# A change to a kernel

A Trainium2 kernel in Tile for eight cores. Each change is traced through the code before it is run; then its result is given, and at the end why.

## The inputs

From the reference program:

~~~python
kernel_name = 'mk_prb_d1_jaxref_r4_a9d5df'
~~~

The reference program's inputs, by name, type and shape, before any split over the cores:

~~~text
L0_attn_x: bfloat16 [8, 512, 256]
L0_attn_ln1_g: bfloat16 [256]
L0_attn_ln1_b: bfloat16 [256]
L0_attn_ln2_g: bfloat16 [256]
L0_attn_ln2_b: bfloat16 [256]
L0_attn_att_time_mix: bfloat16 [1, 1, 256]
L0_attn_att_combined_mix: bfloat16 [1, 1, 256]
L0_attn_time_decay: bfloat16 [256]
L0_attn_time_first: bfloat16 [256]
L0_attn_Wk: bfloat16 [256, 256]
L0_attn_Wv: bfloat16 [256, 256]
L0_attn_Wr: bfloat16 [256, 256]
L0_attn_Wo: bfloat16 [256, 256]
L0_attn_ffn_time_mix: bfloat16 [1, 1, 256]
L0_attn_ffn_combined_mix: bfloat16 [1, 1, 256]
L0_attn_Fk: bfloat16 [1024, 256]
L0_attn_Fv: bfloat16 [256, 1024]
L0_attn_Fr: bfloat16 [256, 256]
L0_ffn_norm_weight: bfloat16 [256]
L0_ffn_router_weight: bfloat16 [16, 256]
L0_ffn_router_bias: bfloat16 [16]
L0_ffn_fc1_weight: bfloat16 [16, 1024, 256]
L0_ffn_fc1_bias: bfloat16 [16, 1024]
L0_ffn_fc2_weight: bfloat16 [16, 256, 1024]
L0_ffn_fc2_bias: bfloat16 [16, 256]
~~~

## The kernel

This version passes the check below. Parts that the changes do not touch are left out, as marked.

~~~python
import numpy as np
import concourse.bass as bass
from concourse import mybir
BF = mybir.dt.bfloat16
F32 = mybir.dt.float32
I32 = mybir.dt.int32
U32 = mybir.dt.uint32
A = mybir.AluOpType
AF = mybir.ActivationFunctionType
AX = mybir.AxisListType
RG = [list(range(8))]
EPS = 1e-5
ROUNDS = 6
MESH = ("core_a", "core_b", "hbm")
def input_shard_spec():
    return {
# ... lines 17 to 19 left out
        "L0_ffn_fc2_weight": (MESH, None, None),
        "L0_ffn_fc2_bias": (MESH, None),
    }
def kernel(tc, ins, outs):
# ... lines 24 to 30 stand in the diff
            return pp.tile([128, 1024], BF, name="tp")
        def ps_sm():
            return pp.tile([128, 512], F32, name="sm")
        def ps_tk():
            return pp.tile([128, 512], F32, name="tk")
        def ps_mm():
            return pp.tile([128, 512], F32, name="mm")
# ... lines 38 to 50 stand in the diff
        NV = len(vnames)
        vrow = cp.tile([NV, 256], BF, name="vrow")
# ... lines 53 to 66 stand in the diff
        for e in range(2):
# ... lines 68 to 155 stand in the diff
            V.bn_stats(st[:, i, :], x[:, i, :])
        for i in range(4):
            V.bn_aggr(mv[:, i, :], st[:, i, :])
        vv = wp.tile([128, 4], F32, name="vv")
        V.tensor_scalar(out=vv[:], in0=mv[:, :, 1], scalar1=1.0 + EPS, scalar2=EPS * EPS, op0=A.mult, op1=A.add)
        s = wp.tile([128, 4], F32, name="s")
        G.tensor_tensor(out=s[:], in0=vv[:], in1=mhalf[:], op=A.pow)
        wp16 = wp.tile([16, 256], F32, name="wp16")
        V.tensor_tensor(out=wp16[:], in0=rw[:], in1=nw16[:], op=A.mult)
        sq = wp.tile([16, 256], F32, name="sq")
        ss = wp.tile([16, 1], F32, name="ss")
        S_.activation(sq[:], wp16[:], AF.Square, accum_out=ss[:])
# ... lines 168 to 174 stand in the diff
            T.transpose(wtp[:, k * 16:(k + 1) * 16], wp16[:, k * 128:(k + 1) * 128], idf[0:16, 0:16])
        whl = wp.tile([128, 2, 2, 16], BF, name="whl")
        wtv = wtp[:, 0:32].rearrange("p (k e) -> p k e", k=2)
        V.tensor_copy(whl[:, :, 0, :], wtv)
        V.tensor_tensor(out=whl[:, :, 1, :], in0=wtv, in1=whl[:, :, 0, :], op=A.subtract)
# ... lines 180 to 195 left out
        L = wp.tile([128, 4, 16], F32, name="L")
        mW = wp.tile([128, 4, 16], F32, name="mW")
        def b4(ap):
            return ap.unsqueeze(2).broadcast_to([128, 4, 16])
        def b16(ap):
            return ap.unsqueeze(1).broadcast_to([128, 4, 16])
# ... lines 202 to 208 stand in the diff
        V.tensor_copy(lt[:, 0:512], ltp[0:16, :])
        lr = wp.tile([16, 514], F32, name="lr")
        with tc.collective(replica_groups=RG, shared_outs=[lr[:]], sems=1) as cc:
            (rv,) = cc.sems
            inc = cc.remote_dma_broadcast_einops(lr[:], lt[:], remote_sem=rv, rearrange="R (S e) f -> S (R e) f")
# ... lines 214 to 284 stand in the diff
        inc_t = wp.tile([128, 64], F32, name="inc_t")
        V.tensor_tensor_scan(out=inc_t[:], data0=d0[:], data1=wpp[:, 64:128], initial=0.0, op0=A.mult, op1=A.add)
        exc = wp.tile([128, 2, 8, 4], F32, name="exc")
        exf = exc[:].rearrange("p e r i -> p (e r i)")
        V.tensor_tensor(out=exf, in0=inc_t[:], in1=wpp[:, 64:128], op=A.subtract)
        pos = wp.tile([128, 64], F32, name="pos")
# ... lines 291 to 362 stand in the diff
        T.transpose(vtp[:, 32:48], b1row[:], idb[0:16, 0:16])
        vc = cp.tile([128, 48], F32, name="vc")
        for k in range(2):
            V.tensor_copy(vc[:, k * 16:k * 16 + NV], vtp[:, k * 16:k * 16 + NV])
        V.tensor_copy(vc[:, 32:48], vtp[:, 32:48])
        def vec(n, k):
            return vc[:, k * 16 + n:k * 16 + n + 1]
        c1 = cp.tile([128, 2, 2], F32, name="c1")
        for blk, (tmi, cmi) in enumerate([(2, 3), (8, 9)]):
# ... lines 372 to 380 left out
        def transpose_w(name, nat, nb, nk, scale=None, eng=None):
            o = wp.tile([128, nk, nb * 128], BF, name=name)
            blocks = [(k, b) for k in range(nk) for b in range(nb)]
            for c0 in range(0, len(blocks), 8):
                tp = ps_tp()
                part = blocks[c0:c0 + 8]
                for n, (k, b) in enumerate(part):
                    T.transpose(tp[:, n * 128:(n + 1) * 128], nat[:, b, k * 128:(k + 1) * 128], idb[:])
                of = o[:].rearrange("p k c -> p (k c)")[:, c0 * 128:(c0 + len(part)) * 128]
                src = tp[:, 0:len(part) * 128]
                if scale is None:
                    if eng == "v":
                        V.tensor_copy(of, src)
                    else:
                        S_.copy(of, src)
                elif isinstance(scale, float):
                    S_.activation(of, src, AF.Copy, scale=scale)
                else:
# ... lines 399 to 431 stand in the diff
        V.memset(Ai[:, :, 0:1], 0.0)
        V.memset(Bi[:, :, 0:1], 0.0)
# ... lines 434 to 441 stand in the diff
            vp = ps_mm()
            for k in range(2):
                T.matmul(vp[:], wvT[:, k, m * 128:(m + 1) * 128], xm[:, k, :], start=k == 0, stop=k == 1)
            V.tensor_tensor(out=kv[:, m, :], in0=vp[:], in1=kk[:, m, :], op=A.mult)
            rpz = ps_mm()
            for k in range(2):
                T.matmul(rpz[:], wrT[:, k, m * 128:(m + 1) * 128], xm[:, k, :], start=k == 0, stop=k == 1)
            S_.activation(th[:, m, :], rpz[:], AF.Tanh, scale=0.5)
            V.tensor_tensor_scan(out=Bi[:, m, 1:513], data0=ed[:, m:m + 1].broadcast_to([128, 512]), data1=kk[:, m, :],
                                 initial=0.0, op0=A.mult, op1=A.add)
# ... lines 452 to 464 stand in the diff
        mv2 = wp.tile([128, 4, 2], F32, name="mv2")
# ... lines 466 to 468 left out
        for h in range(2):
            op = ps_mm()
            for i2 in range(2):
                i = 2 * h + i2
                reg = op[:, i2 * 256:(i2 + 1) * 256]
# ... lines 474 to 480 stand in the diff
            hs = slice(2 * h, 2 * h + 2)
            V.tensor_scalar(out=vv2[:, hs], in0=mv2[:, hs, 1], scalar1=EPS, scalar2=None, op0=A.add)
            G.tensor_tensor(out=s2[:, hs], in0=vv2[:, hs], in1=mhalf[:, hs], op=A.pow)
            V.scalar_tensor_tensor(out=ns2[:, hs], in0=mv2[:, hs, 0], scalar=-1.0, in1=s2[:, hs], op0=A.mult, op1=A.mult)
# ... lines 485 to 490 stand in the diff
                T.transpose(ztp2[:, k * 512 + i * 128:k * 512 + (i + 1) * 128], z2[:, i, k * 128:(k + 1) * 128], idb[:])
        X3 = wp.tile([128, 2, 514], BF, name="X3")
        V.memset(X3[:, :, 0:1], 0.0)
# ... lines 494 to 501 stand in the diff
            for k in range(2):
                T.matmul(fp[:], fkT[:, k, f * 128:(f + 1) * 128], xm2[:, k, :], start=k == 0, stop=k == 1)
# ... lines 504 to 511 stand in the diff
            rp2 = ps_mm()
            for i2 in range(2):
                i = 2 * h + i2
                for k in range(2):
                    T.matmul(rp2[:, i2 * 256:(i2 + 1) * 256], xm2[:, k, i * 128:(i + 1) * 128], frT[:, k, :], start=k == 0, stop=k == 1)
            S_.activation(th2[:, 2 * h:2 * h + 2, :].rearrange("p a f -> p (a f)"), rp2[:], AF.Tanh, scale=0.5)
            vp2 = ps_mm()
            for i2 in range(2):
                i = 2 * h + i2
                for f in range(8):
                    T.matmul(vp2[:, i2 * 256:(i2 + 1) * 256], k2[:, f, i * 128:(i + 1) * 128], fvT[:, f, :], start=f == 0, stop=f == 7)
# ... lines 523 to 592 stand in the diff
            for i2 in range(2):
                i = 2 * h + i2
                reg = ap_[:, i2 * 256:(i2 + 1) * 256]
                for n in range(8):
                    T.matmul(reg, ST[:, i, n, :], yr[:, n % 4, n // 4, :], start=n == 0, stop=False)
# ... lines 598 to 604 left out
        with tc.collective(replica_groups=RG, shared_outs=[fa[:]], sems=1) as cc:
            (rv,) = cc.sems
            inc = cc.remote_dma_broadcast_einops(fa[:], fin[:], remote_sem=rv, repeat="R p i f -> S p R i f")
            cc.wait_inc(rv, inc, acquire=[fa[:]])
        for r in range(8):
            eng = [SY, S_][r % 2]
            eng.dma_start(out=out[r].rearrange("(i p) f -> p i f", p=128), in_=fa[:, r])
~~~

## The check

Each version is built for the chip and then run in the instruction-level simulator with its race detector on. The run must end, and the outputs must be finite and agree with the reference within bounds. A version can fail by a data race, a semaphore race, a deadlock, NaN or inf, wrong values, a read of memory that it has not written, or a refusal by the build. The simulator fills memory that was never written with NaN and refuses most reads of bytes that still belong to an earlier tile. Tile gives a tile its slot at its first write; tiles of one tag take their slots in the order in which the code first writes them, while other ready work may be reordered; a deadlock over slots is found when the kernel is built.

## Change 1, to the kernel above

~~~diff
--- before.py
+++ after.py
@@ -24,7 +24,6 @@
     nc = tc.nc
     out = outs[0]
     V, S_, G, T, SY = nc.vector, nc.scalar, nc.gpsimd, nc.tensor, nc.sync
-    zall = nc.dram_tensor("zall", [4096, 256], BF)
     with tc.sbuf_pool(name="cst", bufs=1) as cp, tc.sbuf_pool(name="wk", bufs=1) as wp, \
             tc.sbuf_pool(name="rot", bufs=2) as rp, tc.psum_pool(name="ps", bufs=2) as pp:
         def ps_tp():
@@ -38,13 +37,16 @@
         x = wp.tile([128, 4, 256], BF, name="x")
         SY.dma_start(out=x[:], in_=ins["L0_attn_x"][0].rearrange("(i p) f -> p i f", p=128))
         rw = cp.tile([16, 256], BF, name="rw")
-        SY.dma_start(out=rw[:], in_=ins["L0_ffn_router_weight"][:, :])
+        S_.dma_start(out=rw[:], in_=ins["L0_ffn_router_weight"][:, :])
         nw16 = cp.tile([16, 256], BF, name="nw16")
-        SY.dma_start(out=nw16[:], in_=ins["L0_ffn_norm_weight"][:].unsqueeze(0).broadcast_to([16, 256]))
-        rb = cp.tile([128, 16], BF, name="rb")
-        SY.dma_start(out=rb[:], in_=ins["L0_ffn_router_bias"][:].unsqueeze(0).broadcast_to([128, 16]))
-        rbc = cp.tile([16, 1], BF, name="rbc")
-        SY.dma_start(out=rbc[:], in_=ins["L0_ffn_router_bias"][:].unsqueeze(1))
+        S_.dma_start(out=nw16[:], in_=ins["L0_ffn_norm_weight"][:].unsqueeze(0).broadcast_to([16, 256]))
+        def load_w(name, nb, cols, src):
+            t = wp.tile([128, nb, cols], BF, name=name)
+            SY.dma_start(out=t[:], in_=src.rearrange("(b p) f -> p b f", p=128))
+            return t
+        wk_n = load_w("wk_n", 2, 256, ins["L0_attn_Wk"][:, :])
+        wv_n = load_w("wv_n", 2, 256, ins["L0_attn_Wv"][:, :])
+        wr_n = load_w("wr_n", 2, 256, ins["L0_attn_Wr"][:, :])
         vnames = ["L0_attn_ln1_g", "L0_attn_ln1_b", "L0_attn_att_time_mix", "L0_attn_att_combined_mix",
                   "L0_attn_time_decay", "L0_attn_time_first", "L0_attn_ln2_g", "L0_attn_ln2_b",
                   "L0_attn_ffn_time_mix", "L0_attn_ffn_combined_mix", "L0_ffn_norm_weight"]
@@ -53,14 +55,7 @@
         for n, nm in enumerate(vnames):
             a = ins[nm]
             a = a[0] if len(a.shape) == 3 else a[:].unsqueeze(0)
-            SY.dma_start(out=vrow[n:n + 1, :], in_=a)
-        def load_w(name, nb, cols, src):
-            t = wp.tile([128, nb, cols], BF, name=name)
-            SY.dma_start(out=t[:], in_=src.rearrange("(b p) f -> p b f", p=128))
-            return t
-        wk_n = load_w("wk_n", 2, 256, ins["L0_attn_Wk"][:, :])
-        wv_n = load_w("wv_n", 2, 256, ins["L0_attn_Wv"][:, :])
-        wr_n = load_w("wr_n", 2, 256, ins["L0_attn_Wr"][:, :])
+            [S_, SY][n % 2].dma_start(out=vrow[n:n + 1, :], in_=a)
         wnat = wp.tile([128, 4, 2048], BF, name="wnat", tag="big16")
         f1_n = [wnat[:, e].rearrange("p (b f) -> p b f", b=8) for e in range(2)]
         f2_n = [wnat[:, 2 + e].rearrange("p (b f) -> p b f", b=2) for e in range(2)]
@@ -68,88 +63,29 @@
             SY.dma_start(out=f1_n[e], in_=ins["L0_ffn_fc1_weight"][e].rearrange("(b p) f -> p b f", p=128))
         b1row = cp.tile([16, 128], BF, name="b1row")
         SY.dma_start(out=b1row[:], in_=ins["L0_ffn_fc1_bias"][:, :].rearrange("e (b p) -> (e b) p", p=128))
-        b2row = [cp.tile([1, 256], BF, name=f"b2row{e}") for e in range(2)]
         for e in range(2):
-            SY.dma_start(out=b2row[e][:], in_=ins["L0_ffn_fc2_bias"][e:e + 1, :])
+            SY.dma_start(out=f2_n[e], in_=ins["L0_ffn_fc2_weight"][e].rearrange("(b p) f -> p b f", p=128))
         wo_n = load_w("wo_n", 2, 256, ins["L0_attn_Wo"][:, :])
         fk_n = load_w("fk_n", 8, 256, ins["L0_attn_Fk"][:, :])
         fr_n = load_w("fr_n", 2, 256, ins["L0_attn_Fr"][:, :])
-        for e in range(2):
-            SY.dma_start(out=f2_n[e], in_=ins["L0_ffn_fc2_weight"][e].rearrange("(b p) f -> p b f", p=128))
         fv_n = load_w("fv_n", 2, 1024, ins["L0_attn_Fv"][:, :])
+        b2row = cp.tile([1, 2, 256], BF, name="b2row")
+        SY.dma_start(out=b2row[:], in_=ins["L0_ffn_fc2_bias"][:, :].unsqueeze(0))
+        rb = cp.tile([128, 16], BF, name="rb")
+        SY.dma_start(out=rb[:], in_=ins["L0_ffn_router_bias"][:].unsqueeze(0).broadcast_to([128, 16]))
         idf = cp.tile([128, 128], F32, name="idf")
-        G.memset(idf[:], 1.0)
+        V.memset(idf[:], 1.0)
         G.affine_select(idf[:], idf[:], pattern=[[-1, 128]], compare_op=A.is_equal, fill=0.0, base=0, channel_multiplier=1)
         idb = cp.tile([128, 128], BF, name="idb")
         V.tensor_copy(idb[:], idf[:])
+        mhalf = cp.tile([128, 4], F32, name="mhalf")
+        V.memset(mhalf[:], -0.5)
+        phalf = cp.tile([16, 1], F32, name="phalf")
+        V.memset(phalf[:], 0.5)
         onesb = cp.tile([128, 128], BF, name="onesb")
         V.memset(onesb[:], 1.0)
         onesf = cp.tile([128, 128], F32, name="onesf")
         V.memset(onesf[:], 1.0)
-        mhalf = cp.tile([128, 4], F32, name="mhalf")
-        V.memset(mhalf[:], -0.5)
-        phalf = cp.tile([16, 1], F32, name="phalf")
-        V.memset(phalf[:], 0.5)
-        tri = cp.tile([128, 128], BF, name="tri")
-        G.affine_select(tri[:], onesb[:], pattern=[[1, 128]], compare_op=A.is_ge, fill=0.0, base=0, channel_multiplier=-1)
-        pidx = cp.tile([128, 1], I32, name="pidx")
-        G.iota(pidx[:], pattern=[[0, 1]], base=0, channel_multiplier=1)
-        pcol = cp.tile([128, 1], F32, name="pcol")
-        V.tensor_copy(pcol[:], pidx[:])
-        jint = cp.tile([128, 1], I32, name="jint")
-        V.tensor_scalar(out=jint[:], in0=pidx[:], scalar1=15, scalar2=None, op0=A.bitwise_and)
-        jcol = cp.tile([128, 1], F32, name="jcol")
-        V.tensor_copy(jcol[:], jint[:])
-        i16 = cp.tile([128, 16], I32, name="i16")
-        G.iota(i16[:], pattern=[[1, 16]], base=0, channel_multiplier=0)
-        f16 = cp.tile([128, 16], F32, name="f16")
-        V.tensor_copy(f16[:], i16[:])
-        jm = cp.tile([128, 16], F32, name="jm")
-        V.tensor_scalar(out=jm[:], in0=f16[:], scalar1=jcol[:], scalar2=None, op0=A.is_equal)
-        jmh = cp.tile([128, 16], F32, name="jmh")
-        V.tensor_scalar(out=jmh[:], in0=jm[:], scalar1=-0.5, scalar2=None, op0=A.mult)
-        eb = cp.tile([128, 128], F32, name="eb")
-        V.memset(eb[:], 0.0)
-        V.memset(eb[0:64, 0:64], 1.0)
-        V.memset(eb[64:128, 64:128], 1.0)
-        e2 = cp.tile([128, 2], F32, name="e2")
-        V.memset(e2[:], 0.0)
-        V.memset(e2[0:1, 0:1], 1.0)
-        V.memset(e2[64:65, 1:2], 1.0)
-        rsel = []
-        for h in range(2):
-            t = cp.tile([16, 2, 4, 16], F32, name=f"rsel{h}")
-            V.memset(t[:], 1.0)
-            G.affine_select(t[:], t[:], pattern=[[-1, 2], [-4, 4], [0, 16]], compare_op=A.is_equal, fill=0.0,
-                            base=-2 * h, channel_multiplier=1)
-            rsel.append(t)
-        i512 = rp.tile([128, 512], I32, name="i512", tag="itmp", bufs=1)
-        G.iota(i512[:], pattern=[[1, 512]], base=0, channel_multiplier=0)
-        f512 = cp.tile([128, 512], F32, name="f512")
-        V.tensor_copy(f512[:], i512[:])
-        i1664 = rp.tile([128, 16, 64], I32, name="i1664", tag="itmp", bufs=1)
-        G.iota(i1664[:], pattern=[[1, 16], [0, 64]], base=0, channel_multiplier=0)
-        oh_io = cp.tile([128, 16, 64], BF, name="oh_io")
-        G.tensor_copy(oh_io[:], i1664[:])
-        i1664 = rp.tile([128, 16, 64], I32, name="i1664b", tag="itmp", bufs=1)
-        G.iota(i1664[:], pattern=[[0, 16], [0, 2], [1, 32]], base=0, channel_multiplier=0)
-        ck_io = cp.tile([128, 16, 64], BF, name="ck_io")
-        G.tensor_copy(ck_io[:], i1664[:])
-        isl = rp.tile([128, 64, 8], I32, name="isl", tag="itmp", bufs=1)
-        G.iota(isl[:], pattern=[[1, 64], [0, 8]], base=1, channel_multiplier=0)
-        sl_io = cp.tile([128, 64, 8], BF, name="sl_io")
-        G.tensor_copy(sl_io[:], isl[:])
-        eq = []
-        for e in range(2):
-            for half in range(2):
-                t = cp.tile([32, 8, 16], BF, name=f"eq{e}{half}")
-                V.memset(t[:], 1.0)
-                G.affine_select(t[:], t[:], pattern=[[-2, 8], [0, 16]], compare_op=A.is_equal, fill=0.0,
-                                base=-16 * half - e, channel_multiplier=1)
-                eq.append(t)
-        d0 = cp.tile([128, 64], F32, name="d0")
-        V.memset(d0[:], 1.0)
-        V.memset(d0[:, 32:33], 0.0)
         st = wp.tile([128, 4, 6], F32, name="st")
         mv = wp.tile([128, 4, 2], F32, name="mv")
         for i in range(4):
@@ -168,7 +104,7 @@
         bnd = wp.tile([16, 1], F32, name="bnd")
         G.tensor_tensor(out=bnd[:], in0=ss[:], in1=phalf[:], op=A.pow)
         lt = wp.tile([16, 514], F32, name="lt")
-        V.scalar_tensor_tensor(out=lt[:, 512:513], in0=bnd[:], scalar=-16.16, in1=rbc[:], op0=A.mult, op1=A.add)
+        V.tensor_scalar(out=lt[:, 512:513], in0=bnd[:], scalar1=-16.16, scalar2=None, op0=A.mult)
         V.tensor_scalar(out=lt[:, 513:514], in0=bnd[:], scalar1=32.32 / 16.0, scalar2=None, op0=A.mult)
         wtp = ps_sm()
         for k in range(2):
@@ -202,7 +138,6 @@
         V.tensor_tensor(out=mW[:], in0=b4(mv[:, :, 0]), in1=b16(sumw[:]), op=A.mult)
         V.tensor_tensor(out=L[:], in0=lgp[:, 0:64].rearrange("p (i e) -> p i e", i=4), in1=mW[:], op=A.subtract)
         V.tensor_tensor(out=L[:], in0=L[:], in1=b4(s[:]), op=A.mult)
-        V.tensor_tensor(out=L[:], in0=L[:], in1=b16(rb[:]), op=A.add)
         ltp = ps_sm()
         for i in range(4):
             T.transpose(ltp[0:16, i * 128:(i + 1) * 128], L[:, i, :], idf[:])
@@ -214,71 +149,114 @@
             cc.wait_inc(rv, inc, acquire=[lr[:]])
         ns = wp.tile([128, 4], F32, name="ns")
         V.scalar_tensor_tensor(out=ns[:], in0=mv[:, :, 0], scalar=-1.0, in1=s[:], op0=A.mult, op1=A.mult)
+        zf = wp.tile([128, 4, 256], F32, name="zf", tag="t4a")
         z = wp.tile([128, 4, 256], BF, name="z")
-        for i in range(4):
-            V.tensor_scalar(out=z[:, i, :], in0=x[:, i, :], scalar1=s[:, i:i + 1], scalar2=ns[:, i:i + 1], op0=A.mult, op1=A.add)
-        zview = zall[:, :].rearrange("(c p) f -> p c f", p=128)
-        with tc.collective(replica_groups=RG, shared_outs=[zview], sems=1) as cc:
-            (rv,) = cc.sems
-            inc = cc.remote_dma_broadcast_einops(zview, z[:], remote_sem=rv, repeat="R p i f -> S p (R i) f")
-            cc.wait_inc(rv, inc, acquire=[zview])
-        mx = wp.tile([128, 4], F32, name="mx")
-        V.tensor_reduce(out=mx[:], in_=L[:], axis=AX.X, op=A.max)
-        dl = wp.tile([128, 4, 16], F32, name="dl")
-        V.tensor_tensor(out=dl[:], in0=L[:], in1=b4(mx[:]), op=A.subtract)
-        pe = wp.tile([128, 4, 16], F32, name="pe")
-        S_.activation(pe[:], dl[:], AF.Exp)
+        zl = wp.tile([128, 4, 256], BF, name="zl")
+        for i in range(4):
+            S_.activation(zf[:, i, :], x[:, i, :], AF.Identity, scale=s[:, i:i + 1], bias=ns[:, i:i + 1])
+        for i in range(4):
+            V.tensor_copy(z[:, i, :], zf[:, i, :])
+            G.tensor_tensor(out=zl[:, i, :], in0=zf[:, i, :], in1=z[:, i, :], op=A.subtract)
+        pidx = cp.tile([128, 1], I32, name="pidx")
+        G.iota(pidx[:], pattern=[[0, 1]], base=0, channel_multiplier=1)
+        jint = cp.tile([128, 1], I32, name="jint")
+        V.tensor_scalar(out=jint[:], in0=pidx[:], scalar1=15, scalar2=None, op0=A.bitwise_and)
+        jcol = cp.tile([128, 1], F32, name="jcol")
+        V.tensor_copy(jcol[:], jint[:])
+        rsel = []
+        for h in range(2):
+            t = cp.tile([16, 2, 4, 16], F32, name=f"rsel{h}")
+            V.memset(t[:], 1.0)
+            G.affine_select(t[:], t[:], pattern=[[-1, 2], [-4, 4], [0, 16]], compare_op=A.is_equal, fill=0.0,
+                            base=-2 * h, channel_multiplier=1)
+            rsel.append(t)
+        eb = cp.tile([128, 128], F32, name="eb")
+        V.memset(eb[:], 0.0)
+        V.memset(eb[0:64, 0:64], 1.0)
+        V.memset(eb[64:128, 64:128], 1.0)
+        sjp = ps_sm()
+        jt = cp.tile([128, 128], F32, name="jt")
+        V.tensor_scalar(out=jt[:], in0=onesf[:], scalar1=jcol[:], scalar2=None, op0=A.mult)
+        T.transpose(sjp[:, 0:128], jt[:], idf[:])
+        sj = cp.tile([128, 128], F32, name="sj")
+        V.scalar_tensor_tensor(out=sj[:], in0=sjp[:, 0:128], scalar=jcol[:], in1=eb[:], op0=A.is_equal, op1=A.mult)
+        sjh = cp.tile([128, 128], F32, name="sjh")
+        V.tensor_scalar(out=sjh[:], in0=sj[:], scalar1=-0.5, scalar2=None, op0=A.mult)
+        em = cp.tile([128, 2], F32, name="em")
+        V.memset(em[:], 1.0)
+        for sg, b_ in ((1, 0), (-1, 16)):
+            G.affine_select(em[:], em[:], pattern=[[-64 * sg, 2]], compare_op=A.is_gt, fill=0.0, base=b_, channel_multiplier=sg)
+        e16 = cp.tile([16, 2], F32, name="e16")
+        V.memset(e16[:], 1.0)
+        G.affine_select(e16[:], e16[:], pattern=[[-1, 2]], compare_op=A.is_equal, fill=0.0, base=0, channel_multiplier=1)
+        tri = cp.tile([128, 128], BF, name="tri")
+        G.affine_select(tri[:], onesb[:], pattern=[[1, 128]], compare_op=A.is_ge, fill=0.0, base=0, channel_multiplier=-1)
+        d0 = cp.tile([128, 64], F32, name="d0")
+        V.memset(d0[:], 1.0)
+        V.memset(d0[:, 32:33], 0.0)
+        isl = rp.tile([128, 64], I32, name="isl", bufs=1)
+        G.iota(isl[:], pattern=[[1, 64]], base=1, channel_multiplier=0)
+        sl_io = cp.tile([128, 64, 16], BF, name="sl_io")
+        hp_ = tc.high_priority()
+        hp_.__enter__()
         P0, P1 = ps_tk(), ps_tk()
+        rs0 = rsel[0][:].rearrange("r a b c -> r (a b c)")
+        rs1 = rsel[1][:].rearrange("r a b c -> r (a b c)")
         ini = ps_sm()
-        T.matmul(ini[:, 0:2], rsel[0][:].rearrange("r a b c -> r (a b c)"), lr[:, 512:514], start=True, stop=True)
-        T.matmul(P0[:], rsel[0][:].rearrange("r a b c -> r (a b c)"), lr[:, 0:512], start=True, stop=True)
-        T.matmul(P1[:], rsel[1][:].rearrange("r a b c -> r (a b c)"), lr[:, 0:512], start=True, stop=True)
-        tkp = ps_sm()
-        for i in range(4):
-            T.transpose(tkp[:, i * 16:(i + 1) * 16], lr[:, i * 128:(i + 1) * 128], idf[0:16, 0:16])
-        ltk = wp.tile([128, 2, 8, 4], F32, name="ltk")
-        V.tensor_copy(ltk[:].rearrange("p e r i -> p i r e"), tkp[:, 0:64].rearrange("p (i r e) -> p i r e", i=4, r=8))
-        steps = wp.tile([128, ROUNDS + 1], F32, name="steps")
-        los = wp.tile([128, ROUNDS + 1], F32, name="los")
-        V.tensor_copy(los[:, 0:1], ini[:, 0:1])
-        V.tensor_copy(steps[:, 0:1], ini[:, 1:2])
-        for r in range(1, ROUNDS + 1):
-            V.tensor_scalar(out=steps[:, r:r + 1], in0=steps[:, 0:1], scalar1=1.0 / 16 ** r, scalar2=None, op0=A.mult)
+        T.matmul(ini[:, 0:2], rs0, lr[:, 512:514], start=True, stop=True)
+        T.matmul(P0[:], rs0, lr[:, 0:512], start=True, stop=True)
+        T.matmul(P1[:], rs1, lr[:, 0:512], start=True, stop=True)
+        step = wp.tile([128, ROUNDS], F32, name="step")
+        J = wp.tile([128, ROUNDS], F32, name="J")
+        se = wp.tile([128, ROUNDS, 2], F32, name="se")
+        lo0 = wp.tile([128, 1], F32, name="lo0")
+        V.tensor_copy(lo0[:], ini[:, 0:1])
+        V.tensor_copy(step[:, 0:1], ini[:, 1:2])
+        V.tensor_tensor(out=J[:, 0:1], in0=jcol[:], in1=step[:, 0:1], op=A.mult)
         thr = wp.tile([128, ROUNDS], F32, name="thr")
-        V.scalar_tensor_tensor(out=thr[:, 0:1], in0=jcol[:], scalar=steps[:, 0:1], in1=los[:, 0:1], op0=A.mult, op1=A.add)
+        V.tensor_tensor(out=thr[:, 0:1], in0=J[:, 0:1], in1=lo0[:], op=A.add)
+        for r in range(1, ROUNDS):
+            V.tensor_scalar(out=step[:, r:r + 1], in0=step[:, 0:1], scalar1=1.0 / 16 ** r, scalar2=None, op0=A.mult)
+        V.tensor_scalar(out=J[:], in0=step[:], scalar1=jcol[:], scalar2=None, op0=A.mult)
+        for e in range(2):
+            V.tensor_scalar(out=se[:, :, e], in0=step[:], scalar1=em[:, e:e + 1], scalar2=None, op0=A.mult)
+        l16e = wp.tile([16, 2], F32, name="l16e")
+        V.tensor_scalar(out=l16e[:], in0=e16[:], scalar1=lr[:, 512:513], scalar2=None, op0=A.mult)
         cD = wp.tile([128, ROUNDS], F32, name="cD")
         cA = wp.tile([128, ROUNDS], F32, name="cA")
-        nn = wp.tile([128, ROUNDS], F32, name="nn")
+        bs = wp.tile([128, ROUNDS, 2], F32, name="bs")
         for r in range(ROUNDS):
             jk = rp.tile([128, 512], BF, name="jk")
             V.tensor_scalar(out=jk[:], in0=P0[:], scalar1=thr[:, r:r + 1], scalar2=None, op0=A.is_ge, op1=A.add,
                             accum_out=cD[:, r:r + 1])
             jk2 = rp.tile([128, 512], BF, name="jk2")
             S_.activation(jk2[:], P1[:], AF.Sign, bias=thr[:, r:r + 1], scale=-1.0, accum_out=cA[:, r:r + 1])
-            r1 = rp.tile([128, 16], F32, name="r1")
-            V.tensor_scalar(out=r1[:], in0=jm[:], scalar1=cD[:, r:r + 1], scalar2=None, op0=A.mult)
-            r2 = rp.tile([128, 16], F32, name="r2")
-            V.scalar_tensor_tensor(out=r2[:], in0=jmh[:], scalar=cA[:, r:r + 1], in1=r1[:], op0=A.mult, op1=A.add)
             cnt = ps_sm()
-            T.matmul(cnt[:, 0:16], eb[:], r2[:], start=True, stop=True)
-            jk3 = rp.tile([128, 16], F32, name="jk3")
-            V.tensor_scalar(out=jk3[:, 0:15], in0=cnt[:, 1:16], scalar1=-768.0, scalar2=None, op0=A.is_ge, op1=A.add,
-                            accum_out=nn[:, r:r + 1])
-            V.scalar_tensor_tensor(out=los[:, r + 1:r + 2], in0=nn[:, r:r + 1], scalar=steps[:, r:r + 1],
-                                   in1=los[:, r:r + 1], op0=A.mult, op1=A.add)
+            T.matmul(cnt[:, 0:1], sj[:], cD[:, r:r + 1], start=True, stop=False)
+            T.matmul(cnt[:, 0:1], sjh[:], cA[:, r:r + 1], start=False, stop=True)
+            V.scalar_tensor_tensor(out=bs[:, r, :], in0=cnt[:, 0:1].broadcast_to([128, 2]), scalar=-768.0, in1=se[:, r, :],
+                                   op0=A.is_ge, op1=A.mult)
             if r + 1 < ROUNDS:
-                V.scalar_tensor_tensor(out=thr[:, r + 1:r + 2], in0=jcol[:], scalar=steps[:, r + 1:r + 2],
-                                       in1=los[:, r + 1:r + 2], op0=A.mult, op1=A.add)
-        re = wp.tile([128, 2], F32, name="re")
-        V.tensor_scalar(out=re[:], in0=e2[:], scalar1=los[:, ROUNDS:ROUNDS + 1], scalar2=None, op0=A.mult)
+                lop = ps_sm()
+                n_ = 0
+                T.matmul(lop[:, 0:1], rs0, lr[:, 512:513], start=True, stop=False)
+                for r_ in range(r + 1):
+                    for e in range(2):
+                        n_ += 1
+                        T.matmul(lop[:, 0:1], eb[:], bs[:, r_, e:e + 1], start=False, stop=n_ == 2 * r + 2)
+                V.tensor_tensor(out=thr[:, r + 1:r + 2], in0=J[:, r + 1:r + 2], in1=lop[:, 0:1], op=A.add)
         t2p = ps_sm()
-        T.matmul(t2p[:, 0:2], onesf[:], re[:], start=True, stop=True)
-        t2 = wp.tile([128, 2], F32, name="t2")
-        V.tensor_copy(t2[:], t2p[:, 0:2])
+        T.matmul(t2p[:, 0:2], onesf[0:16, :], l16e[:], start=True, stop=False)
+        for r in range(ROUNDS):
+            T.matmul(t2p[:, 0:2], onesf[:], bs[:, r, :], start=False, stop=r == ROUNDS - 1)
+        tkp = ps_sm()
+        for i in range(4):
+            T.transpose(tkp[:, i * 16:(i + 1) * 16], lr[:, i * 128:(i + 1) * 128], idf[0:16, 0:16])
+        ltk = wp.tile([128, 2, 8, 4], F32, name="ltk")
+        V.tensor_copy(ltk[:].rearrange("p e r i -> p i r e"), tkp[:, 0:64].rearrange("p (i r e) -> p i r e", i=4, r=8))
         mask = wp.tile([128, 64], BF, name="mask")
-        for e in range(2):
-            V.tensor_scalar(out=mask[:, e * 32:(e + 1) * 32], in0=ltk[:, e].rearrange("p r i -> p (r i)"),
-                            scalar1=t2[:, e:e + 1], scalar2=None, op0=A.is_ge)
+        V.tensor_tensor(out=mask[:].rearrange("p (e c) -> p e c", e=2), in0=ltk[:].rearrange("p e r i -> p e (r i)"),
+                        in1=t2p[:, 0:2].unsqueeze(2).broadcast_to([128, 2, 32]), op=A.is_ge)
         wpp = ps_sm()
         T.matmul(wpp[:, 64:128], onesb[:], mask[:], start=True, stop=True)
         T.matmul(wpp[:, 0:64], tri[:], mask[:], start=True, stop=True)
@@ -291,72 +269,44 @@
         V.tensor_tensor(out=pos[:], in0=exf, in1=wpp[:, 0:64], op=A.add)
         sel = wp.tile([128, 64], F32, name="sel")
         V.scalar_tensor_tensor(out=sel[:], in0=pos[:], scalar=256.0, in1=mask[:], op0=A.is_le, op1=A.mult)
-        psel = wp.tile([128, 64], F32, name="psel")
-        V.tensor_tensor(out=psel[:], in0=pos[:], in1=sel[:], op=A.mult)
-        qi = wp.tile([128, 64], I32, name="qi")
-        V.tensor_scalar(out=qi[:], in0=psel[:], scalar1=-1.0, scalar2=None, op0=A.add)
-        hl = wp.tile([128, 2, 64], I32, name="hl")
-        V.tensor_scalar(out=hl[:, 0, :], in0=qi[:], scalar1=4, scalar2=None, op0=A.arith_shift_right)
-        V.tensor_scalar(out=hl[:, 1, :], in0=qi[:], scalar1=15, scalar2=None, op0=A.bitwise_and)
-        hlb = wp.tile([128, 2, 64], BF, name="hlb")
-        V.tensor_copy(hlb[:], hl[:])
         loc = wp.tile([128, 64], F32, name="loc")
         V.tensor_tensor(out=loc[:].rearrange("p (a i) -> p a i", i=4), in0=pos[:].rearrange("p (a i) -> p a i", i=4),
                         in1=exc[:].rearrange("p e r i -> p (e r) i")[:, :, 0:1].broadcast_to([128, 16, 4]), op=A.subtract)
-        locb = wp.tile([128, 64], BF, name="locb")
-        V.tensor_tensor(out=locb[:], in0=loc[:], in1=sel[:], op=A.mult)
         cms = wp.tile([128, 8, 4, 2], BF, name="cms")
-        V.tensor_copy(cms[:].rearrange("p r i e -> p e r i"), locb[:].rearrange("p (e r i) -> p e r i", e=2, r=8))
-        OH = wp.tile([128, 16, 64], BF, name="OH")
-        V.tensor_tensor(out=OH[:], in0=oh_io[:], in1=hlb[:, 0, :].unsqueeze(1).broadcast_to([128, 16, 64]), op=A.is_equal)
-        B = wp.tile([128, 4, 16, 64], BF, name="B", tag="b8")
-        V.tensor_tensor(out=B[:, 3], in0=oh_io[:], in1=hlb[:, 1, :].unsqueeze(1).broadcast_to([128, 16, 64]), op=A.is_equal)
-        S_.activation(B[:, 0], B[:, 3], AF.Copy, scale=pcol[:])
-        V.tensor_tensor(out=B[:, 1], in0=B[:, 3], in1=ck_io[:], op=A.mult)
-        V.tensor_tensor(out=B[:, 2], in0=B[:, 3], in1=locb[:].unsqueeze(1).broadcast_to([128, 16, 64]), op=A.mult)
-        OHv = OH[:].rearrange("p h (e c) -> p h e c", e=2)
-        Bv = B[:, 0:3].rearrange("p a l (e c) -> p (a l) e c", e=2)
-        rip = ps_sm()
-        for c in range(32):
-            T.matmul(rip[0:32, 0:96], OHv[:, :, :, c], Bv[:, :, :, c], start=c == 0, stop=c == 31)
-        rib = wp.tile([32, 3, 16, 2], BF, name="rib")
-        V.tensor_copy(rib[:].rearrange("p a l e -> p (a l e)"), rip[0:32, 0:96])
-        ixp = ps_sm()
-        for q in range(4):
-            T.matmul(ixp[:, q * 48:(q + 1) * 48], eq[q][:].rearrange("r b l -> r (b l)"),
-                     rib[:, :, :, q // 2], start=True, stop=True)
-        ixm = wp.tile([128, 12, 16], F32, name="ixm")
-        V.tensor_tensor(out=ixm[:], in0=ixp[:, 0:192].rearrange("p (a l) -> p a l", l=16),
-                        in1=jm[:].unsqueeze(1).broadcast_to([128, 12, 16]), op=A.mult)
-        att = wp.tile([128, 4, 3], F32, name="att")
-        V.tensor_reduce(out=att[:].rearrange("p q a -> p (q a)"), in_=ixm[:], axis=AX.X, op=A.add)
-        tok = wp.tile([128, 4], U32, name="tok")
-        V.scalar_tensor_tensor(out=tok[:], in0=att[:, :, 1], scalar=128.0, in1=att[:, :, 0], op0=A.mult, op1=A.add)
-        gt = [wp.tile([128, 256], BF, name=f"gt{q}") for q in range(4)]
-        for q in range(4):
-            G.indirect_dma_start(out=gt[q][:], out_offset=None, in_=zall[:, :],
-                                 in_offset=bass.IndirectOffsetOnAxis(ap=tok[:, q:q + 1], axis=0))
-        ci = wp.tile([128, 4], I32, name="ci")
-        V.tensor_copy(ci[:], att[:, :, 1])
-        li = wp.tile([128, 4], I32, name="li")
-        V.tensor_scalar(out=li[:], in0=att[:, :, 2], scalar1=-1.0, scalar2=None, op0=A.add)
-        ri = wp.tile([128, 4], I32, name="ri")
-        V.tensor_scalar(out=ri[:], in0=ci[:], scalar1=2, scalar2=None, op0=A.arith_shift_right)
-        mi = wp.tile([128, 4], I32, name="mi")
-        V.tensor_scalar(out=mi[:], in0=li[:], scalar1=4, scalar2=None, op0=A.arith_shift_right)
-        l16 = wp.tile([128, 4], I32, name="l16")
-        V.tensor_scalar(out=l16[:], in0=li[:], scalar1=15, scalar2=None, op0=A.bitwise_and)
-        dd = wp.tile([128, 4], F32, name="dd")
-        V.scalar_tensor_tensor(out=dd[:], in0=mi[:], scalar=128.0, in1=l16[:], op0=A.mult, op1=A.add)
-        V.scalar_tensor_tensor(out=dd[:], in0=ri[:], scalar=16.0, in1=dd[:], op0=A.mult, op1=A.add)
-        PM = wp.tile([128, 4, 512], BF, name="PM")
-        for q in range(4):
-            V.tensor_scalar(out=PM[:, q, :], in0=f512[:], scalar1=dd[:, q:q + 1], scalar2=None, op0=A.is_equal)
+        V.tensor_tensor(out=cms[:].rearrange("p r i e -> p e r i"), in0=loc[:].rearrange("p (e r i) -> p e r i", e=2, r=8),
+                        in1=sel[:].rearrange("p (e r i) -> p e r i", e=2, r=8), op=A.mult)
         cmr = wp.tile([128, 8, 4, 2], BF, name="cmr")
         with tc.collective(replica_groups=RG, shared_outs=[cmr[:]], sems=1) as cc:
             (rv,) = cc.sems
             inc = cc.remote_dma_broadcast_einops(cmr[:], cms[:], remote_sem=rv, rearrange="R p S i e -> S p R i e")
             cc.wait_inc(rv, inc, acquire=[cmr[:]])
+        cm = wp.tile([128, 4, 16], BF, name="cm")
+        V.tensor_copy(cm[:].rearrange("p i (r e) -> p r i e", e=2), cmr[:])
+        SM = wp.tile([128, 4, 64, 16], BF, name="SM")
+        dp = [[ps_tk() for _ in range(2)], [ps_sm() for _ in range(2)]]
+        for i in range(4):
+            V.tensor_tensor(out=SM[:, i], in0=sl_io[:], in1=cm[:, i, :].unsqueeze(1).broadcast_to([128, 64, 16]), op=A.is_equal)
+            for k in range(2):
+                for h in range(2):
+                    T.matmul(dp[k][h][:], z[:, i, k * 128:(k + 1) * 128],
+                             SM[:, i, h * 32:(h + 1) * 32, :].rearrange("p l c -> p (l c)"), start=i == 0, stop=i == 3)
+        xs_ = wp.tile([128, 8, 2, 2, 64], BF, name="xs_")
+        for k in range(2):
+            for h in range(2):
+                o_ = xs_[:, :, k, :, h * 32:(h + 1) * 32]
+                i_ = dp[k][h][:].rearrange("p (l r e) -> p r e l", r=8, e=2)
+                if h == 0:
+                    S_.copy(o_, i_)
+                else:
+                    V.tensor_copy(o_, i_)
+        xr = wp.tile([128, 8, 2, 2, 64], BF, name="xr")
+        with tc.collective(replica_groups=RG, shared_outs=[xr[:]], sems=1) as cc:
+            (rv,) = cc.sems
+            inc = cc.remote_dma_broadcast_einops(xr[:].rearrange("p r k e l -> p r (k e l)"), xs_[:].rearrange("p r k e l -> p r (k e l)"),
+                                                 remote_sem=rv, rearrange="R p S f -> S p R f")
+            cc.wait_inc(rv, inc, acquire=[xr[:]])
+        hp_.__exit__(None, None, None)
+        V.tensor_copy(sl_io[:], isl[:].unsqueeze(2).broadcast_to([128, 64, 16]))
         vtp = ps_tp()
         for k in range(2):
             T.transpose(vtp[:, k * 16:k * 16 + NV], vrow[:, k * 128:(k + 1) * 128], idb[0:NV, 0:NV])
@@ -399,33 +349,39 @@
                     assert nb == 8
                     S_.activation(of, src, AF.Copy, scale=scale(c0 // 8))
             return o
-        ztp = ps_tp()
-        for i in range(4):
-            for k in range(2):
-                T.transpose(ztp[:, k * 512 + i * 128:k * 512 + (i + 1) * 128], z[:, i, k * 128:(k + 1) * 128], idb[:])
-        X1 = wp.tile([128, 2, 514], BF, name="X1")
+        X1 = wp.tile([128, 2, 514], F32, name="X1")
+        X1b = wp.tile([128, 2, 512], BF, name="X1b")
         V.memset(X1[:, :, 0:1], 0.0)
         V.memset(X1[:, :, 513:514], 0.0)
         for k in range(2):
-            S_.activation(X1[:, k, 1:513], ztp[:, k * 512:(k + 1) * 512], AF.Identity, scale=vec(0, k), bias=vec(1, k))
-        def mix(name, X, blk, tmi, cmi):
-            xm = wp.tile([128, 2, 512], BF, name=name)
-            for k in range(2):
-                t = rp.tile([128, 512], BF, name="mixt")
-                V.tensor_scalar(out=t[:], in0=X[:, k, 1:513], scalar1=vec(tmi, k), scalar2=None, op0=A.mult)
+            zp = ps_mm()
+            for i in range(4):
+                for n, part in enumerate((z, zl)):
+                    T.matmul(zp[:, i * 128:(i + 1) * 128], part[:, i, k * 128:(k + 1) * 128], idb[:], start=n == 0, stop=n == 1)
+            S_.activation(X1[:, k, 1:513], zp[:], AF.Identity, scale=vec(0, k), bias=vec(1, k))
+            V.tensor_scalar(out=X1b[:, k, :], in0=zp[:], scalar1=vec(0, k), scalar2=vec(1, k), op0=A.mult, op1=A.add)
+        def mix(xm, X, blk, tmi, cmi, dt):
+            for k in range(2):
+                t = rp.tile([128, 512], dt, name=f"mixt{blk}")
+                S_.activation(t[:], X[:, k, 1:513], AF.Copy, scale=vec(tmi, k))
                 if k == 0:
                     V.scalar_tensor_tensor(out=xm[:, 0, :], in0=X[:, 0, 0:512], scalar=c1[:, blk, 0:1], in1=t[:], op0=A.mult, op1=A.add)
                 else:
-                    t2_ = rp.tile([128, 512], BF, name="mixt2")
+                    t2_ = rp.tile([128, 512], dt, name=f"mixu{blk}", bufs=1)
                     V.scalar_tensor_tensor(out=t2_[:], in0=X[:, 1, 0:512], scalar=c1[:, blk, 1:2], in1=t[:], op0=A.mult, op1=A.add)
                     V.scalar_tensor_tensor(out=xm[:, 1, :], in0=X[:, 1, 2:514], scalar=vec(cmi, 1), in1=t2_[:], op0=A.mult, op1=A.add)
-            return xm
         wkT = transpose_w("wkT", wk_n, 2, 2)
         wvT = transpose_w("wvT", wv_n, 2, 2)
         wrT = transpose_w("wrT", wr_n, 2, 2)
-        xm = mix("xm", X1, 0, 2, 3)
-        kk = wp.tile([128, 2, 512], F32, name="kk", tag="t4a")
-        kv = wp.tile([128, 2, 512], F32, name="kv", tag="t4b")
+        xmf = wp.tile([128, 2, 512], F32, name="xmf", tag="t4b")
+        mix(xmf, X1, 0, 2, 3, F32)
+        xm = wp.tile([128, 2, 512], BF, name="xm")
+        xml = wp.tile([128, 2, 512], BF, name="xml")
+        for k in range(2):
+            V.tensor_copy(xm[:, k, :], xmf[:, k, :])
+            G.tensor_tensor(out=xml[:, k, :], in0=xmf[:, k, :], in1=xm[:, k, :], op=A.subtract)
+        kk = wp.tile([128, 2, 512], F32, name="kk")
+        kv = wp.tile([128, 2, 512], F32, name="kv")
         th = wp.tile([128, 2, 512], BF, name="th")
         Ai = wp.tile([128, 2, 513], F32, name="Ai")
         Bi = wp.tile([128, 2, 513], F32, name="Bi")
@@ -434,8 +390,8 @@
         ys = wp.tile([128, 2, 512], BF, name="ys")
         for m in range(2):
             kp = ps_mm()
-            for k in range(2):
-                T.matmul(kp[:], wkT[:, k, m * 128:(m + 1) * 128], xm[:, k, :], start=k == 0, stop=k == 1)
+            for n, (part, k) in enumerate([(xm, 0), (xm, 1), (xml, 0), (xml, 1)]):
+                T.matmul(kp[:], wkT[:, k, m * 128:(m + 1) * 128], part[:, k, :], start=n == 0, stop=n == 3)
             km = rp.tile([128, 512], F32, name="km")
             V.tensor_scalar(out=km[:], in0=kp[:], scalar1=60.0, scalar2=None, op0=A.min)
             S_.activation(kk[:, m, :], km[:], AF.Exp)
@@ -452,13 +408,15 @@
             den = rp.tile([128, 512], F32, name="den")
             V.scalar_tensor_tensor(out=den[:], in0=kk[:, m, :], scalar=eu[:, m:m + 1], in1=Bi[:, m, 0:512], op0=A.mult, op1=A.add)
             rec = rp.tile([128, 512], F32, name="rec")
-            V.reciprocal(out=rec[:], in_=den[:])
+            for c in range(8):
+                V.reciprocal(out=rec[:, c * 64:(c + 1) * 64], in_=den[:, c * 64:(c + 1) * 64])
             V.tensor_tensor_scan(out=Ai[:, m, 1:513], data0=ed[:, m:m + 1].broadcast_to([128, 512]), data1=kv[:, m, :],
                                  initial=0.0, op0=A.mult, op1=A.add)
             num = rp.tile([128, 512], F32, name="num")
             V.scalar_tensor_tensor(out=num[:], in0=kv[:, m, :], scalar=eu[:, m:m + 1], in1=Ai[:, m, 0:512], op0=A.mult, op1=A.add)
-            V.scalar_tensor_tensor(out=num[:], in0=th[:, m, :], scalar=1.0, in1=num[:], op0=A.add, op1=A.mult)
-            V.tensor_tensor(out=ys[:, m, :], in0=num[:], in1=rec[:], op=A.mult)
+            G.tensor_scalar(out=th[:, m, :], in0=th[:, m, :], scalar1=1.0, scalar2=None, op0=A.add)
+            G.tensor_tensor(out=rec[:], in0=rec[:], in1=th[:, m, :], op=A.mult)
+            G.tensor_tensor(out=ys[:, m, :], in0=num[:], in1=rec[:], op=A.mult)
         woT = transpose_w("woT", wo_n, 2, 2, scale=0.5)
         z2 = wp.tile([128, 4, 256], BF, name="z2")
         st2 = wp.tile([128, 4, 6], F32, name="st2")
@@ -474,7 +432,7 @@
                 for k in range(2):
                     T.matmul(reg, ys[:, k, i * 128:(i + 1) * 128], woT[:, k, :], start=k == 0, stop=False)
                 for k in range(2):
-                    T.matmul(op[:, i2 * 256 + k * 128:i2 * 256 + (k + 1) * 128], X1[:, k, 1 + i * 128:1 + (i + 1) * 128], idb[:],
+                    T.matmul(op[:, i2 * 256 + k * 128:i2 * 256 + (k + 1) * 128], X1b[:, k, i * 128:(i + 1) * 128], idb[:],
                              start=False, stop=k == 1)
                 V.bn_stats(st2[:, i, :], reg)
                 V.bn_aggr(mv2[:, i, :], st2[:, i, :])
@@ -485,6 +443,59 @@
             for i2 in range(2):
                 i = 2 * h + i2
                 S_.activation(z2[:, i, :], op[:, i2 * 256:(i2 + 1) * 256], AF.Identity, scale=s2[:, i:i + 1], bias=ns2[:, i:i + 1])
+        f1T = [transpose_w(f"f1T{e}", f1_n[e], 8, 2, scale=lambda k: vec(10, k)) for e in range(2)]
+        f2T = [transpose_w(f"f2T{e}", f2_n[e], 2, 8, eng="v") for e in range(2)]
+        fkT = transpose_w("fkT", fk_n, 8, 2)
+        frT = transpose_w("frT", fr_n, 2, 2)
+        fvT = transpose_w("fvT", fv_n, 2, 8, scale=0.5)
+        ysend = wp.tile([128, 4, 2, 256], BF, name="ysend", tag="t4a")
+        hall = wp.tile([128, 2, 8, 512], BF, name="hall", tag="big16")
+        for e in range(2):
+            h_ = hall[:, e]
+            for f in range(8):
+                hp = ps_tk()
+                for k in range(2):
+                    T.matmul(hp[:], f1T[e][:, k, f * 128:(f + 1) * 128], xr[:, :, k, e, :], start=k == 0, stop=k == 1)
+                S_.activation(h_[:, f, :].rearrange("p (l r) -> p r l", r=8), hp[:].rearrange("p (r l) -> p r l", r=8), AF.Gelu, bias=vc[:, 32 + e * 8 + f:33 + e * 8 + f])
+            for m2 in range(2):
+                yp = ps_sm()
+                for mi_ in range(2):
+                    mt = 2 * m2 + mi_
+                    reg = yp[:, mi_ * 256:(mi_ + 1) * 256]
+                    T.matmul(reg, onesb[0:1, :], b2row[:, e, :], start=True, stop=False)
+                    for f in range(8):
+                        T.matmul(reg, h_[:, f, mt * 128:(mt + 1) * 128], f2T[e][:, f, :], start=False, stop=f == 7)
+                V.tensor_copy(ysend[:, m2 * 2:m2 * 2 + 2, e, :], yp[:].rearrange("p (m f) -> p m f", m=2))
+        yr = wp.tile([128, 4, 2, 256], BF, name="yr", tag="t4b")
+        with tc.collective(replica_groups=RG, shared_outs=[yr[:]], sems=1) as cc:
+            (rv,) = cc.sems
+            inc = cc.remote_dma_broadcast_einops(yr[:], ysend[:], remote_sem=rv, rearrange="R (l S) m e f -> S (l R) m e f")
+            cc.wait_inc(rv, inc, acquire=[yr[:]])
+        Lb = wp.tile([128, 4, 16], F32, name="Lb")
+        V.tensor_tensor(out=Lb[:], in0=L[:], in1=b16(rb[:]), op=A.add)
+        mx = wp.tile([128, 4], F32, name="mx")
+        V.tensor_reduce(out=mx[:], in_=Lb[:], axis=AX.X, op=A.max)
+        V.tensor_tensor(out=Lb[:], in0=Lb[:], in1=b4(mx[:]), op=A.subtract)
+        pe = wp.tile([128, 4, 16], F32, name="pe")
+        S_.activation(pe[:], Lb[:], AF.Exp)
+        gp = wp.tile([128, 4, 16], F32, name="gp")
+        msk = wp.tile([128, 4, 16], F32, name="msk")
+        V.tensor_scalar(out=msk[:], in0=cm[:], scalar1=0.0, scalar2=None, op0=A.is_gt)
+        V.tensor_tensor(out=gp[:], in0=pe[:], in1=msk[:], op=A.mult)
+        gs = wp.tile([128, 4], F32, name="gs")
+        V.tensor_reduce(out=gs[:], in_=gp[:], axis=AX.X, op=A.add)
+        V.tensor_scalar(out=gs[:], in0=gs[:], scalar1=1e-37, scalar2=None, op0=A.max)
+        V.reciprocal(out=gs[:], in_=gs[:])
+        gb = wp.tile([128, 4, 16], BF, name="gb")
+        V.tensor_tensor(out=gb[:], in0=gp[:], in1=b4(gs[:]), op=A.mult)
+        ST = wp.tile([128, 4, 8, 128], BF, name="ST")
+        for i in range(4):
+            V.tensor_tensor(out=SM[:, i], in0=SM[:, i], in1=gb[:, i, :].unsqueeze(1).broadcast_to([128, 64, 16]), op=A.mult)
+            sv = SM[:, i].rearrange("p l (r e) -> p e l r", e=2)
+            stp = ps_tp()
+            for n in range(8):
+                T.transpose(stp[:, n * 128:(n + 1) * 128], sv[:, n // 4, (n % 4) * 16:(n % 4 + 1) * 16, :], idb[:])
+            S_.copy(ST[:, i].rearrange("p n t -> p (n t)"), stp[:])
         ztp2 = ps_tp()
         for i in range(4):
             for k in range(2):
@@ -494,8 +505,8 @@
         V.memset(X3[:, :, 513:514], 0.0)
         for k in range(2):
             S_.activation(X3[:, k, 1:513], ztp2[:, k * 512:(k + 1) * 512], AF.Identity, scale=vec(6, k), bias=vec(7, k))
-        xm2 = mix("xm2", X3, 1, 8, 9)
-        fkT = transpose_w("fkT", fk_n, 8, 2)
+        xm2 = wp.tile([128, 2, 512], BF, name="xm2")
+        mix(xm2, X3, 1, 8, 9, BF)
         k2 = wp.tile([128, 8, 512], BF, name="k2")
         for f in range(8):
             fp = ps_mm()
@@ -504,8 +515,6 @@
             rl = rp.tile([128, 512], BF, name="rl")
             S_.activation(rl[:], fp[:], AF.Relu)
             V.tensor_tensor(out=k2[:, f, :], in0=rl[:], in1=rl[:], op=A.mult)
-        frT = transpose_w("frT", fr_n, 2, 2)
-        fvT = transpose_w("fvT", fv_n, 2, 8, scale=0.5)
         th2 = wp.tile([128, 4, 256], BF, name="th2")
         sk = wp.tile([128, 4, 256], F32, name="sk")
         for h in range(2):
@@ -523,70 +532,6 @@
             V.scalar_tensor_tensor(out=sk[:, 2 * h:2 * h + 2, :].rearrange("p a f -> p (a f)"),
                                    in0=th2[:, 2 * h:2 * h + 2, :].rearrange("p a f -> p (a f)"), scalar=1.0,
                                    in1=vp2[:], op0=A.add, op1=A.mult)
-        f1T = [transpose_w(f"f1T{e}", f1_n[e], 8, 2, scale=lambda k: vec(10, k)) for e in range(2)]
-        f2T = [transpose_w(f"f2T{e}", f2_n[e], 2, 8, eng="v") for e in range(2)]
-        ysend = wp.tile([128, 4, 2, 256], BF, name="ysend", tag="t4a")
-        for e in range(2):
-            gtp = ps_tp()
-            for half in range(2):
-                for k in range(2):
-                    T.transpose(gtp[:, k * 256 + half * 128:k * 256 + (half + 1) * 128], gt[2 * e + half][:, k * 128:(k + 1) * 128], idb[:])
-            zs = rp.tile([128, 2, 256], BF, name="zs")
-            V.tensor_copy(zs[:].rearrange("p k t -> p (k t)"), gtp[:, 0:512])
-            h_ = rp.tile([128, 8, 256], BF, name="h_")
-            for f2 in range(4):
-                hp = ps_tk()
-                for fi in range(2):
-                    f = f2 * 2 + fi
-                    for k in range(2):
-                        T.matmul(hp[:, fi * 256:(fi + 1) * 256], f1T[e][:, k, f * 128:(f + 1) * 128], zs[:, k, :], start=k == 0, stop=k == 1)
-                    S_.activation(h_[:, f, :], hp[:, fi * 256:(fi + 1) * 256], AF.Gelu, bias=vc[:, 32 + e * 8 + f:33 + e * 8 + f])
-            yp = ps_tk()
-            for half in range(2):
-                reg = yp[:, half * 256:(half + 1) * 256]
-                for f in range(8):
-                    T.matmul(reg, h_[:, f, half * 128:(half + 1) * 128], f2T[e][:, f, :], start=f == 0, stop=False)
-                T.matmul(reg, onesb[0:1, :], b2row[e][:], start=False, stop=True)
-            yb = rp.tile([128, 2, 256], BF, name="yb")
-            V.tensor_copy(yb[:].rearrange("p h f -> p (h f)"), yp[:])
-            for m2 in range(2):
-                wpz = ps_tk()
-                for mi_ in range(2):
-                    mt = m2 * 2 + mi_
-                    for half in range(2):
-                        T.matmul(wpz[:, mi_ * 256:(mi_ + 1) * 256], PM[:, 2 * e + half, mt * 128:(mt + 1) * 128], yb[:, half, :],
-                                 start=half == 0, stop=half == 1)
-                V.tensor_copy(ysend[:, m2 * 2:m2 * 2 + 2, e, :], wpz[:].rearrange("p (m f) -> p m f", m=2))
-        yr = wp.tile([128, 4, 2, 256], BF, name="yr", tag="t4b")
-        with tc.collective(replica_groups=RG, shared_outs=[yr[:]], sems=1) as cc:
-            (rv,) = cc.sems
-            inc = cc.remote_dma_broadcast_einops(yr[:], ysend[:], remote_sem=rv, rearrange="R (S l) m e f -> S (l R) m e f")
-            cc.wait_inc(rv, inc, acquire=[yr[:]])
-        cm = wp.tile([128, 4, 2, 8], BF, name="cm")
-        V.tensor_copy(cm[:].rearrange("p i e r -> p r i e"), cmr[:])
-        gp = wp.tile([128, 4, 2, 8], F32, name="gp")
-        V.scalar_tensor_tensor(out=gp[:].rearrange("p i e r -> p i (e r)"), in0=cm[:].rearrange("p i e r -> p i (e r)"), scalar=0.0,
-                               in1=pe[:].rearrange("p i (r e) -> p i e r", e=2), op0=A.is_gt, op1=A.mult) if False else None
-        msk = wp.tile([128, 4, 2, 8], F32, name="msk")
-        V.tensor_scalar(out=msk[:], in0=cm[:], scalar1=0.0, scalar2=None, op0=A.is_gt)
-        V.tensor_tensor(out=gp[:], in0=pe[:].rearrange("p i (r e) -> p i e r", e=2), in1=msk[:], op=A.mult)
-        gs = wp.tile([128, 4], F32, name="gs")
-        V.tensor_reduce(out=gs[:], in_=gp[:].rearrange("p i e r -> p i (e r)"), axis=AX.X, op=A.add)
-        V.tensor_scalar(out=gs[:], in0=gs[:], scalar1=1e-37, scalar2=None, op0=A.max)
-        V.reciprocal(out=gs[:], in_=gs[:])
-        gb = wp.tile([128, 4, 2, 8], BF, name="gb")
-        V.tensor_tensor(out=gb[:].rearrange("p i e r -> p i (e r)"), in0=gp[:].rearrange("p i e r -> p i (e r)"), in1=b4(gs[:]), op=A.mult)
-        SM = wp.tile([128, 4, 2, 512], BF, name="SM", tag="b8")
-        ST = wp.tile([128, 4, 8, 128], BF, name="ST")
-        for i in range(4):
-            for e in range(2):
-                sv = SM[:, i, e, :].rearrange("p (l r) -> p l r", r=8)
-                V.tensor_tensor(out=sv, in0=sl_io[:], in1=cm[:, i, e, :].unsqueeze(1).broadcast_to([128, 64, 8]), op=A.is_equal)
-                V.tensor_tensor(out=sv, in0=sv, in1=gb[:, i, e, :].unsqueeze(1).broadcast_to([128, 64, 8]), op=A.mult)
-            stp = ps_tp()
-            for n in range(8):
-                T.transpose(stp[:, n * 128:(n + 1) * 128], SM[:, i, n // 4, (n % 4) * 128:(n % 4 + 1) * 128], idb[:])
-            S_.copy(ST[:, i].rearrange("p n t -> p (n t)"), stp[:])
         fin = wp.tile([128, 4, 256], BF, name="fin")
         for h in range(2):
             ap_ = ps_mm()
~~~

### Trace

1. Hunks in order.
- `zall` (DRAM) is dropped. Loads move between the SY and S_ queues; `rbc` goes and `rb` is loaded later. `b2row` becomes one [1, 2, 256] tile.
- A large constant block is cut or moved: `pcol, i16, f16, jm, jmh, e2, f512, oh_io, ck_io, eq` go; `pidx, jint, jcol, rsel, eb, tri, d0, isl, sl_io` move lower.
- The bound `lt[:, 512:513]` and `L` lose the router bias.
- `zf` (tag `t4a`), `z` and `zl` are new; the z broadcast goes.
- The search uses `sj, sjh, em, e16, se, bs` and PSUM tags `sm` and `tk`, inside `tc.high_priority()`.
- Gather dispatch becomes a one-hot matmul: `cms, cmr, cm, SM, dp, xs_, xr`. The copy into `sl_io` follows `hp_.__exit__`.
- `X1` becomes F32 with `X1b`; `mix` takes its output tile; k uses hi and lo parts; reciprocal is chunked; GpSimd takes part of the attention output.
- The expert FFN, gating and `ST` move ahead of the channel mix; `hall` shares tag `big16`.

2. Bias removal. Does the selection move? The old code added expert e's bias to every logit of e and to that expert's lower bound. Both lose the same constant, so which 256 tokens lie above the threshold is unchanged. The gate restores it: `V.tensor_tensor(out=Lb[:], in0=L[:], in1=b16(rb[:]), op=A.add)`, with `rb` loaded beforehand on SY. Closed by that line.

3. Search arithmetic. `jt[p, f] = jcol[p]`, its transpose gives jcol[f], and `sj` keeps 1 where p and f share j and a 64-block. So `cnt` at a partition sums the four rows of its j. For P1, -0.5 times the Sign sum is count minus 256 per row, minus 1024 for four rows; 256 tokens therefore means -768, the constant used.
For `em`, the two selects keep p - 64e > 0 and 64e - p + 16 > 0: partitions 1..15 and 65..79, which are j = 1..15 once each. `bs` summed over the block is step times the number of passing j, as the old `nn` times `steps` was.
Round 0: `lop` opens with `rs0` on `lr[:, 512:513]` and adds 2 matmuls, stop at n_ = 2. Round 2 adds 6, stop at 6. Round 4, the last to compute a `lop`, adds 10, stop at 10. Round 5 has none. `t2p` opens with `l16e` (rows 0 and 1, rank 0's two experts) and adds rounds 0..5, stop at r = 5. The thresholds come out as before.

4. PSUM slots of the search. P0 and P1 hold both `tk` slots through round 5. `sm` rotates: ini, cnt, lop, and so on, each read by a Vector instruction before its slot's next holder is needed. After the rounds: t2p, tkp, wpp. wpp needs a slot that t2p or tkp held; t2p's last reader is the `mask` instruction and tkp's the `ltk` copy, both of which wpp itself needs and which come earlier, so no cycle arises. `dp` then takes two `tk` (after P0 and P1) and two `sm` (after wpp, last read by `pos`). Each `dp` bank holds one 512-column group, with `start=i == 0`, so no group clears another's bits. Vector inputs here take one PSUM tensor each (`cnt`, `lop`, `t2p`), within the limit that the Trainium skill's PSUM page sets.

5. One-hot dispatch operands. `SM[:, i]` is written by
`V.tensor_tensor(out=SM[:, i], in0=sl_io[:], in1=cm[:, i, :]..., op=A.is_equal)`.
`cm` is written just above from `cmr`, which the collective acquires. Who writes `sl_io`? Before the block only
`G.iota(isl[:], pattern=[[1, 64]], base=1, channel_multiplier=0)` and
`sl_io = cp.tile([128, 64, 16], BF, name="sl_io")` appear. The first writes `isl`, another tile; the second merely names a tile, and a tile receives its slot at its first write.
In the old code `G.tensor_copy(sl_io[:], isl[:])` stood among the constants. Now the only writer is
`V.tensor_copy(sl_io[:], isl[:].unsqueeze(2).broadcast_to([128, 64, 16]))`,
and it stands after `hp_.__exit__(None, None, None)`, beyond the loop over i, both `xs_` copies and the xr collective.

6. Can scheduling put the copy first? Dependencies come from the access history in code order. Trip i = 0 reads `sl_io` when its history holds no write; so do trips 1, 2 and 3. The later copy is then a write after four reads and must wait for them. The high priority of the block pulls the readers earlier still. Reordering of ready work could not carry the copy over a read that it must follow. So all four reads of 128 x 1024 bf16 elements find a tile without contents. Either the read is refused as one of an unwritten tile, or it takes NaN-filled bytes. This is the finding, and it holds on every schedule.

7. Could NaN be met as a value instead? With NaN the `is_equal` would give 0 and values would be wrong downstream, but the read itself is the earlier event and is a failure in its own right. A slot deadlock at build is conceivable if the reader waited for a slot that only the later writer takes; nothing printed shows the reader waiting for a slot.

8. Remaining places. `zf` and `ysend` share `t4a`: `zf` is last read by the `zl` subtraction, long before `ysend`. `xmf` and `yr` share `t4b`: `xmf` is last read making `xml`. `hall` takes `wnat`'s slot; `f1T` and `f2T` transposes, its last readers, are listed above `hall`'s first write. No cycle in these.

9. Layout of the return path. `hall` columns are (l r), so block mt holds 16 values of l with 8 ranks, partition l*8 + r. The exchange `R (l S) m e f -> S (l R) m e f` replaces r by the source rank. `sv[:, n // 4, (n % 4) * 16:..., :]` has the same l*8 + r order, and `yr[:, n % 4, n // 4, :]` matches. Consistent.

10. GpSimd additions (`zl`, `xml`, `th`, `rec`, `ys`) touch SBUF only. The `b2row[:, e, :]` matmul has one partition on both sides and now opens its group with start. SBUF space cannot be totalled, since lines are left out.

11. Weighing. The read of `sl_io` ahead of its only write is certain and precedes every expert computation. No other fault was found. The forecast is a failure by a read of memory never written, with a build-time deadlock or refusal as the less likely form.

Verdict before the run: it reads memory that it has not written, or goes out of bounds (chance of passing: 3 in 100).

### Result

The version read memory that it had not written, or went out of bounds.

~~~text
concourse.bass_interp.WorkerFailure: Worker process crashed during simulation: 1 (exit code 1), 2 (exit code 1), 3 (exit code 1), 4 (exit code 1), 5 (exit code 1), 6 (exit code 1), 7 (exit code 1), 8 (exit code 1)
Worker 1 raised RuntimeError: Attempt to read data for sbuf tensor sl_io_299 (id: 60) accessed memory that's uninitialized
(The other workers' errors are in this exception's `raised`, and on stderr.)
~~~

## Trying a fix

Steps 5 and 6 of the trace found this: the message's `sl_io_299` (id: 60), named by Worker 1, is the tile `sl_io`, read by the `SM` comparison before its only write. The existing `V.tensor_copy` must stand ahead of `hp_.__enter__()`, directly after the tile's declaration.

~~~diff
--- before.py
+++ after.py
@@ -198,4 +198,5 @@
         G.iota(isl[:], pattern=[[1, 64]], base=1, channel_multiplier=0)
         sl_io = cp.tile([128, 64, 16], BF, name="sl_io")
+        V.tensor_copy(sl_io[:], isl[:].unsqueeze(2).broadcast_to([128, 64, 16]))
         hp_ = tc.high_priority()
         hp_.__enter__()
@@ -307,5 +308,4 @@
             cc.wait_inc(rv, inc, acquire=[xr[:]])
         hp_.__exit__(None, None, None)
-        V.tensor_copy(sl_io[:], isl[:].unsqueeze(2).broadcast_to([128, 64, 16]))
         vtp = ps_tp()
         for k in range(2):
~~~

The copy now follows the `isl` iota and precedes all four comparisons, so each becomes a read after a write. The slots 1 to 64 are exact in bf16. No tile is added, so the declared space is unchanged. The remaining risk is a second fault behind the first, in the exchanges, the left-out lines or the numeric bounds; the trace found none, which makes a pass likely. Chance of passing: 88 in 100.

The patched version passed the check.

The pass confirms that the early write closes the refused read and that no second fault fails the check; the patched version was not run on a chip. The patch cures the fault. It gives up the copy's place behind the search block. "must stand ahead of `hp_.__enter__()`" is too strong: any place before the loop that writes `SM` would do, such as just after `cm` is copied from `cmr`.

## Why change 1 failed

The rule that decides is the check's own: a version can fail by a read of memory that it has not written, and this read of `sl_io` by a Vector instruction is refused. Before the change `G.tensor_copy(sl_io[:], isl[:])` stood among the constants, ahead of every read in code order.

By the code a chip would be harmed as well (not run): `is_equal` would compare leftover SBUF bytes with `cm`, so `SM`, used again for `ST`, would be arbitrary.

The trace in hindsight. The forecast was right. Steps 5 and 6 decided it.

Two slips do not touch the verdict. Step 1 calls `z` new, but the line `z = wp.tile([128, 4, 256], BF, name="z")` is unchanged in the diff; only `zf` and `zl` are new. Step 3's "rank 0's two experts" is loosely put: rows 0 and 1 of `lr` are the rows that rank 0 sent, and they belong to the receiving core's own two experts.

The result settles step 7: the build finished and the read was refused. A finished build also bears out step 8's "No cycle", since a deadlock over slots is found there. It says nothing about the values in steps 2, 3 and 9; the patched version's pass does so as far as the check's inputs and bounds reach.

To carry over. When a change moves a constant's fill lower in a Tile kernel, check that its write still precedes, in code order, every read of that tile; a high-priority block or reordering cannot supply a write that comes later.
